# A change to a kernel

A Trainium2 kernel in raw Bass. Each change is traced through the code before it is run; then its result is given, and at the end why.

## The inputs

From the reference program:

~~~python
kernel_name = 'mk_conv_preact_d4_conv_nchw512_r2_edd2a7'
~~~

The reference program's inputs, by name, type and shape:

~~~text
x: float32 [8, 256, 32, 32]
L0_conv_in_w: float32 [256, 256]
L0_conv_in_b: float32 [256]
L0_conv_c1_w: float32 [128, 128]
L0_conv_c1_b: float32 [128]
L0_conv_c2_w: float32 [128, 128, 2, 2]
L0_conv_c2_b: float32 [128]
L0_conv_c3_w: float32 [128, 128, 2, 2]
L0_conv_c3_b: float32 [128]
L0_conv_out_w: float32 [256, 128]
L0_conv_out_b: float32 [256]
L0_conv_xw1: float32 [40, 128]
L0_conv_dtw1: float32 [128, 8]
L0_conv_dtb1: float32 [128]
L0_conv_Al1: float32 [128, 16]
L0_conv_Dv1: float32 [128]
L0_conv_g1: float32 [128]
L0_conv_be1: float32 [128]
L0_conv_xw2: float32 [40, 128]
L0_conv_dtw2: float32 [128, 8]
L0_conv_dtb2: float32 [128]
L0_conv_Al2: float32 [128, 16]
L0_conv_Dv2: float32 [128]
L0_conv_g2: float32 [128]
L0_conv_be2: float32 [128]
L0_conv_xw3: float32 [40, 128]
L0_conv_dtw3: float32 [128, 8]
L0_conv_dtb3: float32 [128]
L0_conv_Al3: float32 [128, 16]
L0_conv_Dv3: float32 [128]
L0_conv_g3: float32 [128]
L0_conv_be3: float32 [128]
L1_conv_qkv_w: float32 [768, 256]
L1_conv_qkv_b: float32 [768]
L1_conv_proj_w: float32 [256, 256]
L1_conv_proj_b: float32 [256]
L2_conv_wdw: float32 [4, 64, 1, 3, 3]
L2_conv_bdw: float32 [4, 64]
L2_conv_gdw: float32 [4, 64]
L2_conv_bedw: float32 [4, 64]
L2_conv_mdw: float32 [4, 64]
L2_conv_vdw: float32 [4, 64]
L2_conv_ws: float32 [4, 4, 1, 1]
L2_conv_bs: float32 [4]
L2_conv_gs: float32 [4]
L2_conv_bes: float32 [4]
L2_conv_ms: float32 [4]
L2_conv_vs: float32 [4]
L2_conv_wo: float32 [256, 256, 1, 1]
L2_conv_bo: float32 [256]
L2_conv_go: float32 [256]
L2_conv_beo: float32 [256]
L2_conv_mo: float32 [256]
L2_conv_vo: float32 [256]
L3_conv_w_qkv: float32 [256, 768]
L3_conv_b_qkv: float32 [768]
L3_conv_w_out: float32 [256, 256]
L3_conv_b_out: float32 [256]
L3_conv_gamma1: float32 [256]
L3_conv_beta1: float32 [256]
L3_conv_gamma2: float32 [256]
L3_conv_beta2: float32 [256]
~~~

## The kernel

This version passes the check below. Parts that the changes do not touch are left out, as marked.

~~~python
from contextlib import ExitStack
import concourse.bass as bass
from concourse import mybir
F32 = mybir.dt.float32
F32R = mybir.dt.float32r
ACT = mybir.ActivationFunctionType
ALU = mybir.AluOpType
AX = mybir.AxisListType
P = 128
B, C, HH, WW = 8, 256, 32, 32
L = HH * WW
CT = C // P
N = 512
NC = L // N
HEADS, DH = 8, 32
GH = 4
GROUPS = HEADS // GH
KT = L // P
D_IN, NST, R_DT = 128, 16, 8
DPG = P // NST
SG = D_IN // DPG
L2, L3 = L // 4, L // 16
W3 = L2 + L3
COLS = 2 * L + W3
PASS_AT = (0, L, 2 * L)
PASS_W = (L, L, W3)
SUM_LATE = 6
SUM_AFTER_NORM = 8
Y_AT, MEAN_AT, CENTER_AT, SQUARE_AT, VAR_AT, ROOT_AT, SCALE_AT = 3, 5, 4, 5, 7, 7, 8
RATES = (1, 6, 12, 18)
TAPS = [(1, 1)] + [(y, x) for y in range(3) for x in range(3) if (y, x) != (1, 1)]
SCALE = float(DH) ** -0.5
PHASES = GROUPS * NC
HALF_ROWS = (5, 4, 4, 4, 5, 5, 5, 0)
TURN_AT = 7
AHEAD = 3
NORM_AT = 4
PHASE_ROWS = sum(HALF_ROWS) // NC
POOL_SUMS = (0, 1, 2, 3, 5, 6)
DVE_SUMS = (0, 1, 2, 3, 4, 5, 6)
SMALL_U = 1.0 / 128
WSEC = [("in_w", 2 * 256), ("c1", 128), ("c2", 4 * 128), ("c3", 4 * 128),
        ("xb", 3 * 128), ("xc", 3 * 128), ("out", 256),
        ("qkv1", 2 * 768), ("proj1", 2 * 256), ("wo", 2 * 256), ("qkv3", 2 * 768), ("out3", 2 * 256)]
WOFF, WTOT = {}, 0
for _n, _w in WSEC:
    WOFF[_n] = WTOT
    WTOT += _w
VSEC = [("in_b", 2), ("c1_b", 1), ("c2_b", 1), ("c3_b", 1), ("out_b", 2), ("dtb", 3), ("Dv", 3),
        ("g", 3), ("be", 3), ("Al", 3 * SG), ("qkv_b1", 6), ("proj_b", 2),
        ("bn_b", 6), ("bn_g", 6), ("bn_be", 6), ("bn_m", 6), ("bn_v", 6), ("wdw", 18), ("ws", 8),
        ("qkv_b3", 6), ("out3_b", 2), ("gamma1", 2), ("beta1", 2), ("gamma2", 2), ("beta2", 2)]
VOFF, VTOT = {}, 0
for _n, _w in VSEC:
    VOFF[_n] = VTOT
    VTOT += _w
class Signal:
    def __init__(self, sem, per):
        self.sem, self.per = sem, per
    def __call__(self, b, k):
        return self.sem, b * self.per + k
def build(nc, x, wpack, vpack, w8, out):
    with ExitStack() as ctx:
        sb = lambda name, shape, dt=F32: ctx.enter_context(nc.sbuf_tensor(name, shape, dt))
        def sig(name, per):
            return Signal(ctx.enter_context(nc.semaphore(name)), per)
        sem = lambda name: ctx.enter_context(nc.semaphore(name))
# ... lines 68 to 70 left out
        W = sb("W", [P, WTOT])
        V = sb("V", [P, VTOT])
# ... lines 73 to 76 left out
        g8 = sb("g8", [P, P])
        mean128 = sb("mean128", [P, P])
        mean256 = sb("mean256", [P, P])
        ones32 = sb("ones32", [P, 32])
# ... lines 81 to 83 left out
        DW = sb("DW", [P, 2, 9, P])
        MX = sb("MX", [P, 2, 256])
# ... lines 86 to 101 left out
        PS = ctx.enter_context(nc.psum_tensor("PS", [P, 8, N], F32))
        with ExitStack() as over:
            so = lambda name, shape, dt=F32: over.enter_context(nc.sbuf_tensor(name, shape, dt))
# ... lines 105 to 112 left out
        with ExitStack() as over:
            so = lambda name, shape, dt=F32: over.enter_context(nc.sbuf_tensor(name, shape, dt))
            QS = so("QS", [98, NC, HEADS, N], F32R)
            KS = so("KS", [98, HEADS, L], F32R)
            piece = so("piece", [P, 2, 2, L], F32R)
            Vt = so("Vt", [P, KT, C])
            PT = so("PT", [P, 3, GH, N])
            oT = so("oT", [P, CT, L])
# ... lines 121 to 124 left out
        with ExitStack() as over:
            so = lambda name, shape, dt=F32: over.enter_context(nc.sbuf_tensor(name, shape, dt))
            br = so("br", [P, 2, L])
            zm = so("zm", [P, 2, L])
            rl = so("rl", [P, 4, N])
        acc = piece.rearrange("p a b n -> p (a b n)").bitcast(F32).rearrange("p (s j n) -> p s j n", s=2, j=GH)
        triple = lambda a, e, s, k: lambda ps: (a, e, work[:, s, k * W3:k * W3 + W3])[ps]
        pos_of, ln_of, one_of = (triple(work[:, a, :], work[:, e, :], 0, k) for k, (a, e) in enumerate(((4, 5), (2, 3), (9, 6))))
# ... lines 133 to 182 left out
        lm_ps, lm_d, lm_sq, lv_ps = sig("lm_ps", 4), sig("lm_d", 4), sig("lm_sq", 4), sig("lv_ps", 4)
        lv_ln, lv_rs, ln_n = sig("lv_ln", 4), sig("lv_rs", 4), sig("ln_n", 4)
        levels = sig("levels", 10)
        z_ps, z_sb, gated = sig("z_ps", 2), sig("z_sb", 1), sig("gated", 1)
        o_ps, x_new = sig("o_ps", 16), sig("x_new", 16)
        qk_ps, qk_head, qk_rest = sig("qk_ps", 8), sig("qk_head", 8), sig("qk_rest", 8)
        stackedq = [[sig(f"stackedq{g}{j}", 2 * 3 * 16) for j in range(GH)] for g in range(GROUPS)]
        stackedk = [[sig(f"stackedk{g}{j}", 2 * 3 * 16) for j in range(GH)] for g in range(GROUPS)]
        ones_in = sig("ones_in", 16)
        v_ps, v_sb = sig("v_ps", 4), sig("v_sb", 4)
        r_ps, r_max = sig("r_ps", 2 * HEADS * KT * NC), sig("r_max", 2 * HEADS * KT * NC)
        m_both = sig("m_both", 2 * PHASES)
        mt_ps, nm_head, nm_rest = (sig(n, 2 * PHASES) for n in ("mt_ps", "nm_head", "nm_rest"))
# ... lines 196 to 206 left out
        NLOAD = 16 * 7
        NBUILT = 21
        NPREP = 38
        def norm_job(k):
            return [(L, yv[:, 0, :], xg[:, 1, :], 0, 0), (L, yv[:, 1, :], xg[:, 1, :], 0, 0),
                    (W3, yv[:, 2, 0:W3], work[:, 2, 0:W3], 6, 4),
                    (W3, yv[:, 2, N:N + W3], work[:, 3, 0:W3], 7, 5)][k]
        by_chunk = lambda t: t.rearrange("p (c n) -> p c n", c=NC)
        out_v = out.rearrange("b (t p) n -> b p t n", p=P)
        x_v = x.rearrange("b (t p) n -> b p t n", p=P)
        block = ctx.enter_context(nc.Block())
        @block.sync
        def _(sp):
            sp.dma_start(xin[:, :, :], x_v[0]).then_inc(xin_here.sem, 16)
            sp.dma_start(V[:, :], vpack).then_inc(xr_free.sem, 16)
            sp.dma_start(W8[:, :, :, :], w8).then_inc(loaded, 16)
            cuts = [0, WOFF["c1"], WOFF["xb"], WOFF["qkv1"], WOFF["wo"], WOFF["qkv3"], WTOT]
            for a, e in zip(cuts, cuts[1:]):
                sp.dma_start(W[:, a:e], wpack[:, a:e]).then_inc(loaded, 16)
            def attention(b, a):
                for g in range(GROUPS):
                    n = 4 * a + 2 * g
                    def queries(j):
                        for blk, part in enumerate((0, 1, 0)):
                            sp.dma_start(QS[32 * blk:32 * blk + 32, :, GH * g + j, :].bitcast(F32),
                                         by_chunk(piece[32 * j:32 * j + 32, 0, part, :]).bitcast(F32)).then_inc(stackedq[g][j].sem, 16)
                    sp.wait_ge(*qk_rest(b, n + 1))
                    for j in range(AHEAD):
                        queries(j)
                    sp.wait_ge(*qk_rest(b, n + 2))
                    for j in range(GH):
                        for blk, part in enumerate((0, 0, 1)):
                            sp.dma_start(KS[32 * blk:32 * blk + 32, GH * g + j, :].bitcast(F32),
                                         piece[32 * j:32 * j + 32, 1, part, :].bitcast(F32)).then_inc(stackedk[g][j].sem, 16)
                        if j + AHEAD < GH:
                            queries(j + AHEAD)
                for ph in range(PHASES):
                    g, c = divmod(ph, NC)
                    sp.wait_ge(*nm_rest(b, PHASES * a + ph + 1))
                    for part in range(2):
                        sp.dma_start(QS[96 + part:97 + part, c, GH * g:GH * g + GH, :].bitcast(F32),
                                     nm[:, part, :].bitcast(F32)).then_inc(nm_in.sem, 16)
            def sample(b, last):
                sp.wait_ge(*x_new(b, 4))
                if not last:
                    sp.dma_start(xin[:, :, :], x_v[b + 1]).then_inc(xin_here.sem, 16)
                else:
                    sp.dma_start(xin[0:1, 0, 0:N], x_v[b][0:1, 0, 0:N]).then_inc(xin_here.sem, 16)
                ones = ones32[96:98, None, 0:32].broadcast_to((2, HEADS * L // 32, 32))
                sp.dma_start(KS[96:98, :, :].rearrange("p h (r w) -> p (h r) w", w=32).bitcast(F32), ones).then_inc(ones_in.sem, 16)
                attention(b, 0)
                attention(b, 1)
                sp.wait_ge(*x_new(b, 16))
                sp.dma_start(out_v[b], xr[:, :, :]).then_inc(xr_free.sem, 16)
            for b in range(B - 1):
                sample(b, False)
            sample(B - 1, True)
            sp.wait_ge(*xr_free(B - 1, 32))
        @block.gpsimd
        def _(pool):
            nb = [0]
            def step_(ins):
                nb[0] += 1
                ins.then_inc(built, 1)
                pool.wait_ge(built, nb[0])
# ... lines 272 to 289 left out
            for base in (0, -64):
                s4 = sel32[:, :, :].rearrange("p g (d n) -> p g d n", n=NST)
                step_(pool.affine_select(out=s4, in_=s4, compare_op=ALU.not_equal, fill=1.0, base=base,
                                         pattern=[[-8, 8], [-1, 8], [0, NST]], channel_multiplier=1))
            step_(pool.memset(mean128[:, :], 1.0 / 128))
            step_(pool.memset(mean256[:, :], 1.0 / 256))
            step_(pool.memset(ones32[:, :], 1.0))
            step_(pool.memset(eps[:, :], 1e-5))
            step_(pool.memset(mhalf[:, :], -0.5))
            def sample(b):
# ... lines 300 to 324 left out
                for a in range(2):
                    for j in range(GH):
                        pool.wait_ge(*stackedq[1][j](b, (a + 1) * 48))
                        pool.wait_ge(*stackedk[1][j](b, (a + 1) * 48))
                    for ph in range(PHASES - 1):
                        if ph == 2:
                            pool.wait_ge(*pv_ps(b, (PHASES * a + 1) * KT))
                        for k in range(1, len(POOL_SUMS)):
                            i, total = key_step(a, ph, POOL_SUMS[k]), acc[:, ph % 2, :, :]
# ... lines 334 to 342 left out
        def _(act):
# ... lines 344 to 351 left out
            def group_norm(b, s, X):
                act.wait_ge(*gn_gv(b, s + 1))
                act.activation(lnv, PS[:, 6, 0:2], ACT.Ln, scale=4.0 / L, bias=eps[:, :]).then_inc(gn_ln.sem, 1)
                act.wait_ge(*gn_ln(b, s + 1))
                act.activation(rs, lnv, ACT.Exp, scale=-0.5).then_inc(gn_rs.sem, 1)
                act.wait_ge(*gn_rs(b, s + 1))
                act.wait_ge(*gn_sh(b, s + 1))
                act.activation(xg[:, 1, :], X[:, 1, :], ACT.Identity, scale=rs[:, 1:2],
                               bias=sh[:, 1:2]).then_inc(gn_xb.sem, 1)
            def block0(b):
# ... lines 362 to 367 left out
                def magnitude(ps):
                    dl, pos = dl_of(ps), pos_of(ps)
                    act.wait_ge(*pre_ps(b, ps + 1))
                    for a_, e_, s in parts(ps):
                        act.activation(pos[:, a_:e_], dl[:, a_:e_], ACT.Relu, bias=v("dtb", s)).then_inc(sp_pos.sem, 1)
                    for a_, e_, s in parts(ps):
                        act.activation(dl[:, a_:e_], dl[:, a_:e_], ACT.Abs, bias=v("dtb", s)).then_inc(sp_abs.sem, 1)
                def decayed(ps):
                    act.wait_ge(*sp_abs(b, n_parts[ps]))
                    act.activation(dl_of(ps), dl_of(ps), ACT.Exp, scale=-1.0).then_inc(sp_exp.sem, 1)
                def quadratic(ps):
                    act.wait_ge(*sp_exp(b, ps + 1))
                    act.activation(poly_of(ps), dl_of(ps), ACT.Identity, scale=1.0 / 3, bias=mhalf[:, :]).then_inc(sp_q.sem, 1)
                def logarithm(ps):
                    act.activation(one_of(ps), dl_of(ps), ACT.Identity, bias=1.0).then_inc(sp_one.sem, 1)
                    act.activation(ln_of(ps), dl_of(ps), ACT.Ln, bias=1.0).then_inc(sp_ln.sem, 1)
                def coefficient(ps, dst, src_ps, done, bank):
                    at, w = PASS_AT[ps], PASS_W[ps]
                    act.wait_ge(*src_ps(b, ps + 1))
                    src = PS[:, bank:bank + 2, :].rearrange("p a n -> p (a n)") if ps < 2 else PS[:, bank, 0:W3]
                    act.activation(dst[:, at:at + w], src, ACT.Copy).then_inc(done.sem, 1)
                def head_of_step(ps):
                    at, w = PASS_AT[ps], PASS_W[ps]
                    act.wait_ge(*stepx(b, ps + 1))
                    for hh in range(2):
                        r = slice(64 * hh, 64 * hh + 64)
                        act.activation(dstk[r, hh, at:at + w], dl_of(ps)[r, :], ACT.Copy).then_inc(heads_d.sem, 1)
                def head_of_input(ps):
                    at, w = PASS_AT[ps], PASS_W[ps]
                    act.wait_ge(*stepx(b, ps + 1))
                    for hh in range(2):
                        r = slice(64 * hh, 64 * hh + 64)
                        act.activation(ustk[r, hh, at:at + w], ux_of(ps)[r, :], ACT.Copy).then_inc(heads_u.sem, 1)
                magnitude(0)
                act.wait_ge(*f2_ps(b, 1))
# ... lines 403 to 432 left out
                def norm_squares(k):
                    w, ybuf, t, mb, vb = norm_job(k)
                    act.wait_ge(*lm_d(b, k + 1))
                    act.activation(t, ybuf, ACT.Square).then_inc(lm_sq.sem, 1)
                def norm_roots(k):
                    w, ybuf, t, mb, vb = norm_job(k)
                    act.wait_ge(*lv_ps(b, k + 1))
                    src = PS[:, vb:vb + 2, :].rearrange("p a n -> p (a n)")[:, 0:w] if w > N else PS[:, vb, 0:w]
                    act.activation(t, src, ACT.Ln, bias=eps[:, :]).then_inc(lv_ln.sem, 1)
                    act.wait_ge(*lv_ln(b, k + 1))
                    act.activation(t, t, ACT.Exp, scale=-0.5).then_inc(lv_rs.sem, 1)
# ... lines 444 to 461 left out
                            norm_roots(k)
                for k in (2, 3):
                    norm_squares(k)
                for k in (2, 3):
                    norm_roots(k)
            def chan_norm(b, s, X, gamma, beta):
                for c in range(NC):
                    n = NC * s + c
                    for t in range(CT):
                        act.wait_ge(*cm_d(b, 2 * n + t + 1))
                        act.activation(sq[:, 2 * c + t, :], X[:, t, c * N:c * N + N], ACT.Square).then_inc(cm_sq.sem, 1)
                for c in range(NC):
                    n = NC * s + c
                    act.wait_ge(*cv_ps(b, n + 1))
                    act.activation(rstd[:, c, :], PS[:, 2 + c, :], ACT.Ln, bias=eps[:, :]).then_inc(cv_ln.sem, 1)
                    act.wait_ge(*cv_ln(b, n + 1))
                    act.activation(rstd[:, c, :], rstd[:, c, :], ACT.Exp, scale=-0.5).then_inc(cv_rs.sem, 1)
                for c in range(NC):
                    n = NC * s + c
                    act.wait_ge(*cn_n(b, 2 * n + 2))
                    act.activation(X[:, 1, c * N:c * N + N], X[:, 1, c * N:c * N + N], ACT.Identity,
                                   scale=v(gamma, 1), bias=v(beta, 1)).then_inc(cn_xb.sem, 1)
            def attention(b, a):
                bq = ("qkv_b1", "qkv_b3")[a]
                for g in range(GROUPS):
                    for kind in range(2):
                        n = 2 * g + kind
                        act.wait_ge(*qk_ps(b, 4 * a + n + 1))
                        if g == 1:
                            for done in (stackedq, stackedk)[kind][0]:
                                act.wait_ge(*done(b, (a + 1) * 48))
                        src = PS[:, 2 * kind:2 * kind + 2, :].rearrange("p a n -> p (a n)")
                        act.activation(piece[:, kind, 0, :], src, ACT.Identity,
                                       bias=v(bq, 2 * kind + g)).then_inc(qk_head.sem, 1)
                for q in range(2):
                    act.wait_ge(*v_ps(b, 2 * a + q + 1))
                    act.activation(Vt[:, 4 * q:4 * q + 4, :].rearrange("p k c -> p (k c)"),
                                   PS[:, 2 * q:2 * q + 2, :].rearrange("p a n -> p (a n)"), ACT.Copy).then_inc(v_sb.sem, 1)
                def neg_max(ph):
                    n = PHASES * a + ph
                    act.wait_ge(*mt_ps(b, n + 1))
                    if ph >= 1:
                        act.wait_ge(*nm_in(b, 32 * n))
                    act.activation(nm[:, 0, :], PS[0:PHASE_ROWS, 6, 0:P], ACT.Copy, scale=-1.0).then_inc(nm_head.sem, 1)
                def reciprocals(j):
                    act.wait_ge(*pv_ps(b, (j + 1) * KT))
                    act.activation(lr[:, 0, :], PS[:, 1, :], ACT.Ln).then_inc(den_ln.sem, 1)
                    act.wait_ge(*den_ln(b, j + 1))
                    if j % PHASES >= 1:
                        act.wait_ge(*o_raw(b, j))
                    act.activation(lr[:, 1, :], lr[:, 0, :], ACT.Exp, scale=-1.0).then_inc(den_rc.sem, 1)
                neg_max(0)
                for ph in range(PHASES):
                    for kt in range(KT):
                        i = key_step(a, ph, kt)
                        if kt == 0 and ph >= 1:
                            reciprocals(PHASES * a + ph - 1)
                        if i % (PHASES * KT) >= 3:
                            act.wait_ge(*pv_ps(b, i - 2))
                            done = summed(a, *divmod(i % (PHASES * KT) - 3, KT))
                            if done:
                                act.wait_ge(*(sum_pool, sum_dve)[done[0]](b, done[1]))
                        for pr in range(2):
                            act.wait_ge(*s_ps(b, 2 * i + pr + 1))
                            act.activation(PT[:, i % 3, 2 * pr:2 * pr + 2, :], PS[:, 2 + 2 * pr:4 + 2 * pr, :],
                                           ACT.Exp, scale=SCALE).then_inc(p_sb.sem, 1)
                        if kt == TURN_AT and ph < PHASES - 1:
                            neg_max(ph + 1)
                reciprocals(PHASES * a + PHASES - 1)
# ... lines 531 to 566 left out
        def _(dve):
# ... lines 568 to 572 left out
            def prep(ins):
                nprep[0] += 1
                ins.then_inc(prepared, 1)
                dve.wait_ge(prepared, nprep[0])
# ... lines 577 to 593 left out
            def stats(X, n):
                t, c = divmod(n, NC)
                dve.bn_stats(st[:, t, c, :], X[:, t, c * N:c * N + N]).then_inc(gn_st.sem, 1)
            def stats_of_new(b, n):
                dve.wait_ge(*x_new(b, n + 1))
                stats(xr, n % 4)
            quarter = st.rearrange("p t c (e k) -> p t (c e) k", e=2)
            def norm_sum(b, s):
                dve.wait_ge(*gn_st(b, 4 * s + 4))
                dve.tensor_reduce(msum, quarter[:, :, :, 1], AX.X, ALU.add).then_inc(gn_sum.sem, 1)
            def norm_squares(b, s):
                dve.wait_ge(*gn_gm(b, s + 1))
                dve.tensor_tensor(dev, quarter[:, :, :, 1], PS[:, 7, 0:2, None].broadcast_to((P, CT, 4)),
                                  ALU.subtract).then_inc(gn_dev.sem, 1)
                dve.wait_ge(*gn_dev(b, s + 1))
                dve.tensor_tensor(dd, dev, dev, ALU.mult).then_inc(gn_dd.sem, 1)
                dve.wait_ge(*gn_dd(b, s + 1))
                dve.scalar_tensor_tensor(out=dd, in0=dd, scalar=float(L // 4), in1=quarter[:, :, :, 2],
                                         op0=ALU.mult, op1=ALU.add).then_inc(gn_q.sem, 1)
                dve.wait_ge(*gn_q(b, s + 1))
                dve.tensor_reduce(m2, dd, AX.X, ALU.add).then_inc(gn_m2.sem, 1)
            def norm_apply(b, s, X):
                dve.wait_ge(*gn_rs(b, s + 1))
                dve.scalar_tensor_tensor(out=sh, in0=PS[:, 7, 0:2], scalar=-1.0, in1=rs, op0=ALU.mult,
                                         op1=ALU.mult).then_inc(gn_sh.sem, 1)
                dve.wait_ge(*gn_sh(b, s + 1))
                dve.tensor_scalar(xg[:, 0, :], X[:, 0, :], rs[:, 0:1], sh[:, 0:1], ALU.mult, ALU.add).then_inc(gn_xa.sem, 1)
            def group_norm(b, s, X):
                norm_sum(b, s)
                norm_squares(b, s)
                norm_apply(b, s, X)
# ... lines 625 to 628 left out
                def below(ps):
                    poly, dl = poly_of(ps), dl_of(ps)
                    dve.wait_ge(*sp_q(b, ps + 1))
                    dve.wait_ge(*sp_one(b, ps + 1))
                    dve.wait_ge(*sp_ln(b, ps + 1))
                    dve.tensor_scalar(small_of(ps), dl, SMALL_U, None, ALU.is_lt).then_inc(sp_small.sem, 1)
                    dve.tensor_tensor(poly, poly, dl, ALU.mult).then_inc(sp_qu.sem, 1)
# ... lines 636 to 657 left out
                def rests(ps):
                    at, w = PASS_AT[ps], PASS_W[ps]
                    dve.wait_ge(*heads_d(b, 2 * ps + 2))
                    for hh in range(2):
                        r, ro = slice(64 * hh, 64 * hh + 64), slice(64 - 64 * hh, 128 - 64 * hh)
                        dve.tensor_tensor(dstk[ro, hh, at:at + w], dl_of(ps)[r, :], dstk[r, hh, at:at + w].bitcast(F32),
                                          ALU.subtract).then_inc(rests_in.sem, 1)
# ... lines 665 to 680 left out
                def center(k):
                    w, y, t, mb, vb = norm_job(k)
                    dve.wait_ge(*lm_ps(b, k + 1))
                    src = PS[:, mb:mb + 2, :].rearrange("p a n -> p (a n)") if w > N else PS[:, mb, 0:w]
                    dve.tensor_tensor(y, y, src, ALU.subtract).then_inc(lm_d.sem, 1)
                def scale(k):
                    w, y, t, mb, vb = norm_job(k)
                    dve.wait_ge(*lv_rs(b, k + 1))
                    dve.wait_ge(*lm_d(b, k + 1))
                    dve.tensor_tensor(y, y, t, ALU.mult).then_inc(ln_n.sem, 1)
                nl = [0]
                def chain(ins):
                    nl[0] += 1
                    ins.then_inc(levels.sem, 1)
                    dve.wait_ge(*levels(b, nl[0]))
                def state_inputs(n):
                    ps, at, w = n // SG, PASS_AT[n // SG], PASS_W[n // SG]
                    dve.wait_ge(*u_ps(b, n + 1))
                    if n >= 3:
                        dve.wait_ge(*scanned(b, scans(n - 3)))
                    src = PS[:, 2:4, :].rearrange("p a n -> p (a n)")[:, 0:w]
                    dve.tensor_tensor(dBx_slot(n)[:, 0:w], src, Brep[:, at:at + w], ALU.mult).then_inc(dBx_sb.sem, 1)
# ... lines 703 to 765 left out
                def up(fine, coarse, side):
                    fv = fine.rearrange("p (h i w j) -> p h i w j", i=2, w=side, j=2)
                    cv = coarse.rearrange("p (h w) -> p h w", w=side)
                    wide = cv[:, :, :, None].broadcast_to((P, side, side, 2))
                    for i in range(2):
                        chain(dve.tensor_tensor(fv[:, :, i, :, :], fv[:, :, i, :, :], wide, ALU.add))
# ... lines 772 to 803 left out
            def attention(b, a):
                bq = ("qkv_b1", "qkv_b3")[a]
                def rest(g, kind):
                    n = 2 * g + kind
                    dve.wait_ge(*qk_head(b, 4 * a + n + 1))
                    src = PS[:, 2 * kind:2 * kind + 2, :].rearrange("p a n -> p (a n)")
                    dve.scalar_tensor_tensor(out=piece[:, kind, 1, :], in0=src, scalar=v(bq, 2 * kind + g),
                                             in1=piece[:, kind, 0, :].bitcast(F32), op0=ALU.add,
                                             op1=ALU.subtract).then_inc(qk_rest.sem, 1)
                def row_max(n, cc):
                    at = n % PHASE_ROWS
                    dve.wait_ge(*r_ps(b, halves(a, n, cc) + 1))
                    dve.tensor_reduce(mx[:, at, cc:cc + 1], PS[:, row_slot(n, cc), :], AX.X,
                                      ALU.max).then_inc(r_max.sem, 1)
                    if at == PHASE_ROWS - 1 and cc == NC - 1:
                        ph = n // PHASE_ROWS
                        dve.wait_ge(*r_max(b, halves(a, n, NC - 1) + 1))
                        if ph > 0:
                            dve.wait_ge(*mt_ps(b, PHASES * a + ph))
                        dve.tensor_reduce(mboth[:, :], mx[:, :, :], AX.X, ALU.max).then_inc(m_both.sem, 1)
                def neg_max(ph):
                    dve.wait_ge(*nm_head(b, PHASES * a + ph + 1))
                    dve.scalar_tensor_tensor(out=nm[:, 1, :], in0=PS[0:PHASE_ROWS, 6, 0:P], scalar=-1.0,
                                             in1=nm[:, 0, :].bitcast(F32), op0=ALU.mult,
                                             op1=ALU.subtract).then_inc(nm_rest.sem, 1)
                def normalize(ph):
                    g, c = divmod(ph, NC)
                    j, cs = PHASES * a + ph, slice(c * N, c * N + N)
                    dve.wait_ge(*den_rc(b, j + 1))
                    dve.tensor_tensor(oT[:, g, cs], PS[:, 0, :], lr[:, 1, :], ALU.mult).then_inc(o_raw.sem, 1)
                    dve.wait_ge(*o_raw(b, j + 1))
                    dve.tensor_scalar(oT[:, g, cs], oT[:, g, cs], v(bq, 4 + g), None, ALU.add).then_inc(o_sb.sem, 1)
                rest(0, 0)
                rest(0, 1)
                rest(1, 0)
                for n in range(PHASE_ROWS):
                    for cc in range(NC):
                        row_max(n, cc)
                    if n == 2:
                        rest(1, 1)
                neg_max(0)
                for ph in range(PHASES - 1):
                    n = NC * PHASE_ROWS * (ph + 1)
                    for kt in range(KT):
                        if kt == TURN_AT:
                            neg_max(ph + 1)
                        for k in range(HALF_ROWS[kt]):
                            if kt == 0 and k == NORM_AT and ph >= 1:
                                normalize(ph - 1)
                            row_max(*divmod(n, NC))
                            n += 1
                ph = PHASES - 1
                normalize(ph - 1)
                dve.wait_ge(*pv_ps(b, (PHASES * a + 2) * KT))
                for k in range(1, len(DVE_SUMS)):
                    i, total = key_step(a, ph, DVE_SUMS[k]), acc[:, ph % 2, :, :]
                    first = PT[:, key_step(a, ph, 0) % 3, :, :] if k == 1 else total
                    if k > 1:
                        dve.wait_ge(*sum_dve(b, dve_sums(a, k - 1)))
                    dve.wait_ge(*p_sb(b, 2 * i + 2))
                    dve.tensor_tensor(total, first, PT[:, i % 3, :, :], ALU.add).then_inc(sum_dve.sem, 1)
                normalize(ph)
            def residual(b, first, bias, between=None):
                for m in range(CT):
                    for c in range(NC):
# ... lines 869 to 871 left out
                        dve.scalar_tensor_tensor(out=xr[:, m, cs], in0=PS[:, n, :], scalar=v(bias, m),
                                                 in1=xr[:, m, cs], op0=ALU.add, op1=ALU.add).then_inc(x_new.sem, 1)
                        if between is not None and n == 1:
                            between()
                        if n > 0 and first < 12:
                            stats_of_new(b, first + n - 1)
                if first < 12:
# ... lines 879 to 895 left out
                        if n > 0:
                            stats_of_new(b, 8 + n - 1)
                stats_of_new(b, 11)
                group_norm(b, 3, xr)
                chan_norm(b, 0, xg, "gamma1", "beta1")
                for t in range(CT):
                    dve.wait_ge(*(cn_xa, cn_xb)[t](b, 2))
                    dve.tensor_tensor(xr[:, t, :], xr[:, t, :], xg[:, t, :], ALU.add).then_inc(x3n.sem, 1)
                attention(b, 1)
                dve.wait_ge(*o_sb(b, 8))
                dve.wait_ge(*xin_here(b, 32))
                for n in range(CT * NC):
                    stats(xin, n)
                norm_sum(b, 4)
                chan_norm(b, 1, oT, "gamma2", "beta2")
                norm_squares(b, 4)
                dve.wait_ge(*x3n(b, 2))
                residual(b, 12, "out3_b", lambda: norm_apply(b, 4, xin))
        @block.tensor
        def _(pe):
            pe.wait_ge(loaded, NLOAD)
            pe.wait_ge(built, NBUILT)
            for s in range(3):
                pe.matmul(PS[:, s, 0:P], W8[:, s, 0, :], W8[:, s, 1, :], start=True, stop=True).then_inc(folded, 1)
            pe.wait_ge(prepared, NPREP)
            def keep_busy(count):
                for _ in range(count):
                    pe.matmul(PS[:, 5, 0:P], mean128[:, :], mean128[:, :], start=True, stop=True)
            def norm_means(b, s):
                pe.wait_ge(*gn_sum(b, s + 1))
                pe.matmul(PS[:, 7, 0:2], g8[:, :], msum, start=True, stop=True).then_inc(gn_gm.sem, 1)
            def norm_variances(b, s):
                pe.wait_ge(*gn_m2(b, s + 1))
                pe.matmul(PS[:, 6, 0:2], g8[:, :], m2, start=True, stop=True).then_inc(gn_gv.sem, 1)
            def group_norm(b, s):
                if b + s > 0:
                    keep_busy(6)
                norm_means(b, s)
                if b + s > 0:
                    keep_busy(4)
                norm_variances(b, s)
                if b + s > 0:
                    keep_busy(10)
                pe.wait_ge(*gn_xa(b, s + 1))
                pe.wait_ge(*gn_xb(b, s + 1))
            def linear(bank, w, m, X, c, done):
                for k in range(CT):
                    ins = pe.matmul(PS[:, bank, :], w[:, k, m * P:m * P + P], X[:, k, c * N:c * N + N],
                                    start=(k == 0), stop=(k == CT - 1))
                if done is not None:
                    ins.then_inc(done.sem, 1)
            def block0(b):
                for c in range(NC):
                    linear(c, w_in, 0, xg, c, xp_ps)
                for c in range(NC):
                    pe.wait_ge(*xp_sb(b, c + 1))
                    pe.matmul(PS[:, 2 + c, :], w_c1, yv[:, 0, c * N:c * N + N], start=True, stop=True).then_inc(f1_ps.sem, 1)
                pe.wait_ge(*f1_sb(b, 2))
                def coeff(ps, bank, w, done):
                    if ps < 2:
                        for c in range(NC):
                            ins = pe.matmul(PS[:, bank + c, :], w[:, ps, :], f1[:, c * N:c * N + N], start=True, stop=True)
                    else:
                        pe.matmul(PS[:, bank, 0:L2], w[:, 1, :], f23[:, 0:L2], start=True, stop=True)
                        ins = pe.matmul(PS[:, bank, L2:W3], w[:, 2, :], f23[:, L2:W3], start=True, stop=True)
                    ins.then_inc(done.sem, 1)
                coeff(0, 0, Wd, pre_ps)
# ... lines 963 to 987 left out
                def sum_states(q, c):
# ... lines 989 to 994 left out
                    for j in range(4):
                        hc = work[:, 6 + (4 * q + j) % 6, :]
                        src = hc[:, c * N:c * N + N] if ps < 2 else hc[:, c * N:c * N + W3]
                        ins = pe.matmul(PS[32 * j:32 * j + 32, c, 0:N if ps < 2 else W3], ysel[:, q % 4, :], src,
                                        start=(q % 4 == 0), stop=(q % 4 == 3), skip_group_check=True)
                    if c == NC - 1:
                        ins.then_inc(y_ps.sem, 1)
                def level_means(k):
                    w, ybuf, t, mb, vb = norm_job(k)
                    pe.wait_ge(*y_sb(b, k + 1 if k < 2 else 6))
                    for c in range((w + N - 1) // N):
                        wc = min(N, w - c * N)
                        ins = pe.matmul(PS[:, mb + c, 0:wc], mean128[:, :], ybuf[:, c * N:c * N + wc], start=True, stop=True)
                    ins.then_inc(lm_ps.sem, 1)
                def level_variances(k):
                    w, ybuf, t, mb, vb = norm_job(k)
                    pe.wait_ge(*lm_sq(b, k + 1))
                    for c in range((w + N - 1) // N):
                        wc = min(N, w - c * N)
                        ins = pe.matmul(PS[:, vb + c, 0:wc], mean128[:, :], t[:, c * N:c * N + wc], start=True, stop=True)
                    ins.then_inc(lv_ps.sem, 1)
                pe.wait_ge(*crep_sb(b, 3))
                pe.wait_ge(*z_sb(b, 1))
                for n in range(3 * SG):
# ... lines 1019 to 1023 left out
                    for kind, (stk, done) in enumerate(((ustk, u_ps), (dstk, d_ps))):
                        slot = (2, 4 + 2 * (n % 2))[kind]
                        if kind == 0 and n >= 1:
                            pe.wait_ge(*dBx_sb(b, n))
                        if kind == 1 and n >= 2:
                            pe.wait_ge(*scanned(b, scans(n - 2)))
                        for c in range((w + N - 1) // N):
                            wc = min(N, w - c * N)
                            ins = pe.matmul(PS[:, slot + c, 0:wc], sel[:, g % 8, :], stk[:, g // 8, at + c * N:at + c * N + wc],
                                            start=True, stop=True)
                        ins.then_inc(done.sem, 1)
                    for k in range(2):
                        if n == SG * (k + 1) + MEAN_AT:
                            level_means(k)
                        if n == SG * (k + 1) + VAR_AT:
                            level_variances(k)
                    for q in range(12):
                        if n == sum_at(q):
                            if q in (4, 8):
                                pe.wait_ge(*lv_ln(b, q // 4))
                            sum_states(q, 0)
                        if n == sum_at(q) + 1:
                            sum_states(q, 1)
                for q in range(12):
                    for c in range(NC):
                        if sum_at(q) + c >= 3 * SG:
                            sum_states(q, c)
                for k in (2, 3):
                    level_means(k)
                for k in (2, 3):
                    level_variances(k)
                pe.wait_ge(*gated(b, 1))
                for m in range(CT):
                    for c in range(NC):
                        pe.matmul(PS[:, 2 * m + c, :], w_out[:, m * P:m * P + P], work[:, 11, c * N:c * N + N],
                                  start=True, stop=True).then_inc(o_ps.sem, 1)
            def chan_norm(b, s, X):
                for c in range(NC):
                    for t in range(CT):
                        ins = pe.matmul(PS[:, c, :], mean256[:, :], X[:, t, c * N:c * N + N], start=(t == 0), stop=(t == CT - 1))
                    ins.then_inc(cm_ps.sem, 1)
                for c in range(NC):
                    n = NC * s + c
                    pe.wait_ge(*cm_sq(b, 2 * n + 2))
                    for t in range(CT):
                        ins = pe.matmul(PS[:, 2 + c, :], mean256[:, :], sq[:, 2 * c + t, :], start=(t == 0), stop=(t == CT - 1))
                    ins.then_inc(cv_ps.sem, 1)
            def attention(b, a, X):
                wq, kd = w_qkv[a], 96
                def project_qk(g, kind, c):
                    linear(2 * kind + c, wq, 2 * kind + g, X, c, qk_ps if c == NC - 1 else None)
                def project_v(tt):
                    for k in range(CT):
                        ins = pe.matmul(PS[:, tt // 2, (tt % 2) * C:(tt % 2) * C + C], X[:, k, tt * P:tt * P + P],
                                        wq[:, k, 2 * C:3 * C], start=(k == 0), stop=(k == CT - 1))
                    if tt % 4 == 3:
                        ins.then_inc(v_ps.sem, 1)
                def row_scores(n, cc):
                    ph, j, q = n // PHASE_ROWS, n % PHASE_ROWS // 4, n % 4
                    g, c = divmod(ph, NC)
                    h = GH * g + j
                    if c == 0 and q == 0 and cc == 0:
                        pe.wait_ge(*stackedq[g][j](b, (a + 1) * 48))
                        pe.wait_ge(*stackedk[g][j](b, (a + 1) * 48))
                    ahead = 2 if ph == 0 else 1
                    if n % PHASE_ROWS >= ahead:
                        pe.wait_ge(*r_max(b, halves(a, n - ahead, cc) + 1))
                    pe.matmul(PS[:, row_slot(n, cc), :], QS[0:kd, c, h, q * P:q * P + P], KS[0:kd, h, cc * N:cc * N + N],
                              start=True, stop=True).then_inc(r_ps.sem, 1)
                def turn_max(ph):
                    pe.wait_ge(*m_both(b, a * PHASES + ph + 1))
                    pe.transpose(PS[0:PHASE_ROWS, 6, 0:P], mboth[:, :], ident[:, :]).then_inc(mt_ps.sem, 1)
                for kind in range(2):
                    for c in range(NC):
                        if a == 1 and kind == 0:
                            chunk_ready(b, c)
                        project_qk(0, kind, c)
                pe.wait_ge(*qk_rest(b, 4 * a + 1))
                for c in range(NC):
                    project_qk(1, 0, c)
                for n in range(PHASE_ROWS):
                    for cc in range(NC):
                        row_scores(n, cc)
                    if n < NC:
                        if n == 0:
                            pe.wait_ge(*qk_rest(b, 4 * a + 2))
                        project_qk(1, 1, n)
                    elif n < NC + KT:
                        if n - NC in (0, 4):
                            pe.wait_ge(*qk_rest(b, 4 * a + 3 + (n - NC) // 4))
                        project_v(n - NC)
                turn_max(0)
                pe.wait_ge(*v_sb(b, 2 * a + 2))
                pe.wait_ge(*ones_in(b, 16))
                def values(i, between, turn=None):
                    ph, kt = divmod(i % (PHASES * KT), KT)
                    g = ph // NC
                    sums = POOL_SUMS if ph < PHASES - 1 else DVE_SUMS
                    direct = [k for k in range(KT) if k not in sums]
                    pe.wait_ge(*p_sb(b, 2 * i + 2))
                    if kt == 0 and ph > 0:
                        pe.wait_ge(*o_raw(b, i // KT))
                    for j in range(GH):
                        h = GH * g + j
                        ins = pe.matmul(PS[32 * j:32 * j + 32, 0, :], Vt[:, kt, DH * h:DH * h + DH], PT[:, i % 3, j, :],
                                        start=(kt == 0), stop=(kt == KT - 1), skip_group_check=True)
                    if kt not in direct:
                        ins.then_inc(pv_ps.sem, 1)
                    between(1 if kt in direct else 2)
                    if turn is not None:
                        turn_max(turn)
                    if kt in direct:
                        for j in range(GH):
                            ins = pe.matmul(PS[32 * j:32 * j + 32, 1, :], ones32[:, :], PT[:, i % 3, j, :],
                                            start=(kt == direct[0]), stop=False, skip_group_check=True)
                        if kt == KT - 1:
                            between(1)
                            if ph < PHASES - 1:
                                pe.wait_ge(*sum_pool(b, pool_sums(a, ph, len(POOL_SUMS) - 1)))
                            else:
                                pe.wait_ge(*sum_dve(b, dve_sums(a, len(DVE_SUMS) - 1)))
                            for j in range(GH):
                                ins = pe.matmul(PS[32 * j:32 * j + 32, 1, :], ones32[:, :], acc[:, ph % 2, j, :],
                                                start=False, stop=True, skip_group_check=True)
                        ins.then_inc(pv_ps.sem, 1)
                for ph in range(PHASES):
                    g, c = divmod(ph, NC)
                    row = [NC * PHASE_ROWS * (ph + 1), 0]
                    def next_rows(most):
                        for _ in range(min(most, row[1]) if ph < PHASES - 1 else 0):
                            if row[0] % (NC * PHASE_ROWS) == 0:
                                pe.wait_ge(*nm_rest(b, PHASES * a + ph + 1))
                            row_scores(*divmod(row[0], NC))
                            row[0], row[1] = row[0] + 1, row[1] - 1
                    for kt in range(KT):
                        i = key_step(a, ph, kt)
                        row[1] = HALF_ROWS[kt]
                        if kt == 0:
                            if ph > 0:
                                values(i - 1, next_rows)
                            else:
                                next_rows(NC)
                            pe.wait_ge(*nm_in(b, 32 * (PHASES * a + ph + 1)))
                        for pr in range(2):
                            if ph + kt > 0:
                                pe.wait_ge(*p_sb(b, 2 * i - 2 + pr + 1))
                            for jj in range(2):
                                h = GH * g + 2 * pr + jj
                                ins = pe.matmul(PS[:, 2 + 2 * pr + jj, :], KS[:, h, kt * P:kt * P + P], QS[:, c, h, :],
                                                start=True, stop=True)
                            ins.then_inc(s_ps.sem, 1)
                            next_rows(1)
                        if kt > 0:
                            values(i - 1, next_rows, ph + 1 if kt == TURN_AT and ph < PHASES - 1 else None)
                        next_rows(row[1])
                values(key_step(a, PHASES - 1, KT - 1), lambda most: None)
            def chunk_ready(b, n):
                pe.wait_ge(*cn_xa(b, n + 1))
                pe.wait_ge(*cn_xb(b, n + 1))
            def project(b, a, X, between=None):
                for m in range(CT):
                    for c in range(NC):
                        if a == 1 and m == 0:
                            chunk_ready(b, NC + c)
                        if between is not None and m == 0 and c == 1:
                            between()
                        if m == 0 and c == 0:
                            pe.wait_ge(*o_raw(b, 4 * a + 4))
                        linear(2 * m + c, w_proj[a], m, X, c, o_ps)
            def block2(b):
                for t in range(2):
                    for c in range(NC):
                        n = 2 * t + c
                        top = c * (HH // NC)
                        for hh, (ky, kx), (y0, y1, x0, x1), first, last in windows(t, c):
# ... lines 1199 to 1201 left out
                            ins = pe.matmul(dst, DW[:, t, ky * 3 + kx, 64 * hh:64 * hh + 64], src,
                                            start=first, stop=last, skip_group_check=True)
                        ins.then_inc(dw_ps.sem, 1)
                for m in range(2):
# ... lines 1206 to 1213 left out
            for b in range(B):
                block0(b)
                group_norm(b, 1)
                attention(b, 0, xg)
                keep_busy(18)
                pe.wait_ge(*o_sb(b, 4))
                project(b, 0, oT)
# ... lines 1221 to 1231 left out
                pe.wait_ge(*x_new(b, 16))
def row_slot(n, cc):
    return (4 + 2 * (n % 2) if n < PHASE_ROWS else 6) + cc
def halves(a, n, cc):
    return (a * PHASES * PHASE_ROWS + n) * NC + cc
def key_step(a, ph, kt):
    return (PHASES * a + ph) * KT + kt
def pool_sums(a, ph, k):
    return ((PHASES - 1) * a + ph) * (len(POOL_SUMS) - 1) + k
def dve_sums(a, k):
    return (len(DVE_SUMS) - 1) * a + k
def summed(a, ph, kt):
    sums = POOL_SUMS if ph < PHASES - 1 else DVE_SUMS
    if kt not in sums:
        return None
    k = max(1, sums.index(kt))
    return (0, pool_sums(a, ph, k)) if ph < PHASES - 1 else (1, dve_sums(a, k))
def scan_group(n):
    i, j = (n % SG) // 4, n % 4
    return 4 * j + i
def sum_at(q):
    return 4 * q + (SUM_AFTER_NORM if q in (4, 8) else SUM_LATE)
def scans(n):
    return n + 1 if n < 32 else 32 + 4 * (n - 32) + 4
def windows(t, c):
    top, todo = c * (HH // NC), []
    for ky, kx in TAPS:
        for hh in range(2):
            dy, dx = (ky - 1) * RATES[2 * t + hh], (kx - 1) * RATES[2 * t + hh]
            y0, y1 = max(top, -dy), min(top + HH // NC, HH - dy)
            x0, x1 = max(0, -dx), min(WW, WW - dx)
            if y0 < y1 and x0 < x1:
                todo.append((hh, (ky, kx), (y0, y1, x0, x1)))
    ends = {hh: max(i for i, w in enumerate(todo) if w[0] == hh) for hh in range(2)}
    return [(*w, w[1] == (1, 1), i == ends[w[0]]) for i, w in enumerate(todo)]
def kernel(**inputs):
# ... lines 1268 to 1275 left out
    part = {
        "in_w": two(z0("in_w").T), "c1": z0("c1_w").T, "c2": taps(z0("c2_w")), "c3": taps(z0("c3_w")),
        "xb": np.concatenate([np.tile(z0(f"xw{s}")[R_DT:R_DT + NST].T, (1, DPG)) for s in (1, 2, 3)], 1),
        "xc": np.concatenate([np.tile(z0(f"xw{s}")[R_DT + NST:].T, (1, DPG)) for s in (1, 2, 3)], 1),
# ... lines 1280 to 1285 left out
    def bn(n_dw, n_s, n_o):
        return np.concatenate([col(z2(n_dw).reshape(-1)), col(np.repeat(z2(n_s), C // 4)), col(z2(n_o))], 1)
# ... lines 1288 to 1306 left out
    args = [nc.dram_tensor(n, t.shape, F32, kind="ExternalInput").ap() for n, t in arrays.items()]
    out = nc.dram_tensor("out", (B, C, L), F32, kind="ExternalOutput").ap()
# ... lines 1309 to 1312 left out
~~~

## The check

Each version is built for the chip and then run in the instruction-level simulator with its race detector on. The run must end, and the outputs must be finite and agree with the reference within bounds. A version can fail by a data race, a semaphore race, a deadlock, NaN or inf, wrong values, a read of memory that it has not written, or a refusal by the build. The simulator fills memory that was never written with NaN and refuses most reads of bytes that still belong to an earlier tile.

## Change 1, to the kernel above

~~~diff
--- before.py
+++ after.py
@@ -918,9 +918,9 @@
             for s in range(3):
                 pe.matmul(PS[:, s, 0:P], W8[:, s, 0, :], W8[:, s, 1, :], start=True, stop=True).then_inc(folded, 1)
             pe.wait_ge(prepared, NPREP)
-            def keep_busy(count):
+            def keep_busy(count, bank=5):
                 for _ in range(count):
-                    pe.matmul(PS[:, 5, 0:P], mean128[:, :], mean128[:, :], start=True, stop=True)
+                    pe.matmul(PS[:, bank, 0:P], mean128[:, :], mean128[:, :], start=True, stop=True)
             def norm_means(b, s):
                 pe.wait_ge(*gn_sum(b, s + 1))
                 pe.matmul(PS[:, 7, 0:2], g8[:, :], msum, start=True, stop=True).then_inc(gn_gm.sem, 1)
@@ -1052,6 +1052,7 @@
                     level_means(k)
                 for k in (2, 3):
                     level_variances(k)
+                keep_busy(12)
                 pe.wait_ge(*gated(b, 1))
                 for m in range(CT):
                     for c in range(NC):
@@ -1101,6 +1102,7 @@
                 pe.wait_ge(*qk_rest(b, 4 * a + 1))
                 for c in range(NC):
                     project_qk(1, 0, c)
+                keep_busy(20)
                 for n in range(PHASE_ROWS):
                     for cc in range(NC):
                         row_scores(n, cc)
@@ -1112,8 +1114,10 @@
                         if n - NC in (0, 4):
                             pe.wait_ge(*qk_rest(b, 4 * a + 3 + (n - NC) // 4))
                         project_v(n - NC)
+                pe.wait_ge(*v_sb(b, 2 * a + 2))
+                keep_busy(8, 2)
                 turn_max(0)
-                pe.wait_ge(*v_sb(b, 2 * a + 2))
+                keep_busy(3, 2)
                 pe.wait_ge(*ones_in(b, 16))
                 def values(i, between, turn=None):
                     ph, kt = divmod(i % (PHASES * KT), KT)
@@ -1163,6 +1167,7 @@
                                 values(i - 1, next_rows)
                             else:
                                 next_rows(NC)
+                                keep_busy(8, 2)
                             pe.wait_ge(*nm_in(b, 32 * (PHASES * a + ph + 1)))
                         for pr in range(2):
                             if ph + kt > 0:
~~~

### Trace

1. The hunks, in order.
   - `keep_busy(count, bank=5)`: same matmul into `PS[:, bank, 0:P]`, no increment; old callers keep bank 5.
   - block0: `keep_busy(12)` after `level_variances(3)`, before the `gated` wait; bank 5, columns 0 to 127.
   - attention: `keep_busy(20)` after `project_qk(1, 0, c)`; bank 5.
   - attention: the `v_sb` wait moves ahead of `turn_max(0)`, with `keep_busy(8, 2)` before and `keep_busy(3, 2)` after it; bank 2.
   - ph 0, kt 0: `keep_busy(8, 2)` after `next_rows(NC)`, before the `nm_in` wait; bank 2.

2. Operand legality. Both operands are `mean128`, an F32 tensor [128,128] in SBUF, written by `step_(pool.memset(mean128[:, :], 1.0 / 128))` and covered by `pe.wait_ge(built, NBUILT)`. The output is 128 fp32 columns, 512 bytes, inside one 2 KiB bank. No semaphore count changes, since the added matmuls carry no increment.

3. Block0, who uses bank 5? `norm_job(3)` is `(W3, yv[:, 2, N:N + W3], work[:, 3, 0:W3], 7, 5)`, so mb = 7 and vb = 5. W3 = 256 + 64 = 320. `level_variances(2)` writes `PS[:, 4, 0:320]` and raises `lv_ps` to 4b+3; `level_variances(3)` writes `PS[:, 5, 0:320]` and raises it to 4b+4. The next PE instruction is now the first of the twelve matmuls, writing `PS[:, 5, 0:128]`.

4. Does anything hold those twelve until the variances of k = 3 have been read? The reader is ACT, in `norm_roots(3)`: `act.wait_ge(*lv_ps(b, k + 1))`, then `act.activation(t, src, ACT.Ln, bias=eps[:, :])` with `src = PS[:, vb, 0:w]`, that is `PS[:, 5, 0:320]`. Its completion raises `lv_ln` to 4b+4. PE has no wait on that value between `level_variances(3)` and `keep_busy(12)`. Its last wait before the twelve is `pe.wait_ge(*lm_sq(b, k + 1))` with k = 3, which only says that ACT has squared into `work[:, 3, 0:W3]`, an earlier step of ACT. The following `pe.wait_ge(*gated(b, 1))` stands after the added matmuls and orders nothing before them.

5. Could the schedule still be harmless? ACT runs `for k in (2, 3): norm_roots(k)`. For k = 2 it does an Ln on bank 4, waits on `lv_ln`, does an Exp, and only then reaches the wait for `lv_ps` 4b+4. PE issues the twelve with no wait meanwhile. They overwrite variance columns 0 to 127 with 1/128 (128 × 1/128 × 1/128), or run while ACT reads the bank. The Trainium skill's PSUM page states that a TensorE write and a ScalarE read on the same bank and quadrant at one time is a collision, and that PSUM has to be guarded by semaphore. The suspicion holds: write and read of `PS[:, 5, 0:128]` are unordered, in every sample from b = 0 on.

6. Attention, `keep_busy(20)` in bank 5. The projections just issued used banks 0 to 3. PHASE_ROWS = 32 // 2 = 16. `row_slot(0, 1)` = 5, written by PE after the twenty; the skill's PSUM page says matmuls complete in program order, so the scores land last. The a = 0 path is preceded by `group_norm(b, 1)`, which already writes bank 5 after `x_new` work in banks 0 to 3. For a = 1 the neighbouring block2 is partly left out, so nothing further rests on it.

7. `keep_busy(8, 2)` after the moved wait. Bank 2 last held V tiles tt = 4 and 5, read by ACT at q = 1 through `PS[:, 2 * q:2 * q + 2, :]`, which raises `v_sb` to 2a+2. The wait for exactly that value now precedes the eight, so the read is over. The earlier `qk_rest` 4a+4 wait at tt = 4 closed the DVE read of banks 2 and 3.

8. Can the moved wait deadlock? ACT raises `v_sb` after `v_ps`, which PE raised at tt = 3 and 7, before the wait. ACT reaches `neg_max(0)`, needing `mt_ps`, only after both V copies. DVE's row maxima do not need `turn_max(0)` until `neg_max(0)`. No cycle.

9. The three matmuls after `turn_max(0)` and the eight at ph 0, kt 0 write bank 2 before the first `PS[:, 2 + 2 * pr + jj, :]` score matmul. That matmul is the next owner, on the same engine, and it has `start=True`. `next_rows(NC)` writes banks 6 and 7, and `turn_max` writes bank 6, so neither meets bank 2.

10. Weighing. The attention insertions in bank 2 close. The block0 insertion does not: bank 5 holds the variances of job 3 when `keep_busy(12)` writes it, with no wait on `lv_ln`. It is met in the first sample, before any attention code. Wrong values could follow from the overwrite, but the unordered access itself should be reported first, as a data race between TensorE and ScalarE on PSUM bank 5.

Verdict before the run: it fails with a data race (chance of passing: 3 in 100).

### Result

The version failed with a data race.

~~~text
PsumBankConflict: PSUM bank conflict (core 0): Activation READ(PS) and the earlier PE WRITE(PS) both use PSUM bank 5, partitions 0-31, and nothing orders them: the earlier instruction is PE instruction #318 and engine Activation is only synchronized with PE instructions through #309.
Prior Instruction I-20316 :  PE Matmult out=[dt.float32@PS_set+2560:[[4096, 128], [1, 128]]] in=[dt.float32@mean128_set:[[128, 128], [1, 128]], dt.float32@mean128_set:[[128, 128], [1, 128]]] start_tensor_calc=True stop_tensor_calc=True tile_size=(128, 128) tile_position=(0, 0) 
Current Instruction I-3390 : ACT Activation wait:S[lv_ps]>=4 out=[dt.float32@work_set+3072:[[12288, 128], [1, 320]]] in=[dt.float32@PS_set+2560:[[4096, 128], [1, 320]], dt.float32@eps_set:[[1, 128], [1, 1]], 1, 0] func=ActivationFunctionType.Ln  update:S[lv_ln]++1
~~~

## Trying a fix

Step 4 found it. PE instruction #318, writing at `PS_set+2560`, is a `keep_busy(12)` matmul in bank 5; the Activation read of 320 columns that raises `lv_ln` is the Ln of `norm_roots(3)`. PE lacks a wait for that Ln, the fourth `lv_ln` increment of each sample.

~~~diff
--- before.py
+++ after.py
@@ -1053,4 +1053,5 @@
                 for k in (2, 3):
                     level_variances(k)
+                pe.wait_ge(*lv_ln(b, 4))
                 keep_busy(12)
                 pe.wait_ge(*gated(b, 1))
~~~

`lv_ln(b, 4)` is reached when the Ln of `norm_roots(3)` has completed, so its bank 5 read precedes all twelve writes. ACT needs only `lv_ps` 4b+4, which PE raises before the new wait, so no cycle appears; no count changes. The attention matmuls in banks 5 and 2 stand behind their readers' waits or behind earlier writes of PE. The remaining risk is a reader in left-out lines, since the first fault stopped the run before attention was reached. Chance of passing: 90 in 100.

The patched version passed the check.

The pass confirms that the wait for the fourth `lv_ln` orders ACT's bank 5 read before the twelve matmuls; the patched version was not run on a chip. The patch cures the fault and keeps every insertion. It gives up only the overlap of those twelve with `norm_roots(2)` and the Ln of `norm_roots(3)`. The attention insertions passed together with it, and none was tested alone. The printed code shows no other place to mend.

## Why change 1 failed

The deciding rule is on the Trainium skill's PSUM page: two engines that use one bank and quadrant need a semaphore between them. Before the change, the next PE instruction after `level_variances(3)` was the `gated` wait. The producer of `gated` is left out, so it is only likely that it follows the Ln.

A chip can meet the same fault. The matmuls can replace variance columns 0 to 127 by 1/128, or collide with the ScalarE read, which the skill describes as an error with wrong data (not run).

The trace in hindsight. The forecast made before the run was right, and steps 3 to 5 decided it. The wait at 4 in the message puts the fault in sample b = 0, as step 10 said. Step 6 left the a = 1 use of bank 5 open because block2 is partly left out, and the first run stopped in block0, so it did not settle that or the bank 2 insertions of steps 7 to 9. The patched version keeps all of them and passed, so the check finds no fault in them beside the new wait.

To carry over. When filler matmuls are added that write a fixed PSUM bank, find the last accesses by other engines to that bank in the quadrants that the filler writes, and check that waits PE has already made order the filler after them, directly or through other waits. A wait placed after the filler does not count. The next access by another engine must in turn be ordered after the filler, for example by a wait on a later matmul of PE.
